# A change to a kernel

A Trainium2 kernel in Tile for eight cores. Each change is traced through the code before it is run; then its result is given, and at the end why.

## The inputs

From the reference program:

~~~python
kernel_name = 'mk_flamingo_gated_d1_seqx_r4_60c537'
~~~

The reference program's inputs, by name, type and shape, before any split over the cores:

~~~text
x: bfloat16 [4, 512, 256]
ctx_512: bfloat16 [4, 512, 128]
g_xattn: bfloat16 [1]
g_ffn: bfloat16 [1]
L0_xattn_Wk: bfloat16 [256, 256]
L0_xattn_bk: bfloat16 [256]
L0_xattn_Wq: bfloat16 [256, 256]
L0_xattn_bq: bfloat16 [256]
L0_xattn_Wv: bfloat16 [256, 256]
L0_xattn_bv: bfloat16 [256]
L0_xattn_Wck: bfloat16 [128, 256]
L0_xattn_bck: bfloat16 [256]
L0_xattn_Wcq: bfloat16 [256, 256]
L0_xattn_bcq: bfloat16 [256]
L0_xattn_Wcv: bfloat16 [128, 256]
L0_xattn_bcv: bfloat16 [256]
L0_xattn_Wp: bfloat16 [256, 256]
L0_xattn_bp: bfloat16 [256]
L0_ffn_Wg: bfloat16 [256, 8]
L0_ffn_Ws1: bfloat16 [256, 512]
L0_ffn_Ws3: bfloat16 [256, 512]
L0_ffn_Ws2: bfloat16 [512, 256]
L0_ffn_We1: bfloat16 [8, 256, 512]
L0_ffn_We3: bfloat16 [8, 256, 512]
L0_ffn_We2: bfloat16 [8, 512, 256]
~~~

## The kernel

This version passes the check below.

~~~python
from contextlib import ExitStack
import concourse.bass as bass
import concourse.tile as tile
from concourse import mybir
from concourse.masks import make_identity
BF = mybir.dt.bfloat16
HF = mybir.dt.float16
F32 = mybir.dt.float32
I32 = mybir.dt.int32
AF = mybir.ActivationFunctionType
OP = mybir.AluOpType
AX = mybir.AxisListType
ds = bass.ds
EPS = 1e-5
def input_shard_spec():
    return {
        "x": (("core_a", "core_b"), None, None),
        "ctx_512": (("core_a", "core_b"), None, None),
    }
def kernel(tc, ins, outs):
    nc = tc.nc
    x, ctx = ins["x"][:], ins["ctx_512"][:]
    out = outs[0][:]
    pid = nc.partition_id()
    par = pid % 2
    W = {k.replace("L0_xattn_", "").replace("L0_ffn_", ""): v[:] for k, v in ins.items()}
    with (
        tc.sbuf_pool(name="const", bufs=1) as cp,
        tc.sbuf_pool(name="work", bufs=1) as wp,
        tc.sbuf_pool(name="rot", bufs=3) as rp,
    ):
        def ctile(shape, dt, name):
            return cp.tile(shape, dt, name=name)
        stack = ExitStack()
        stack.enter_context(tc.manual_schedule())
        pp = stack.enter_context(tc.psum_pool(name="ps", bufs=1))
        def big(shape, dt, name):
            return pp.tile(shape, dt, name=name, tag="big", bufs=3)
        xs = ctile([128, 4, 256], BF, "xs")
        xv = x[0].rearrange("(j p) d -> p j d", p=128)
        cs = ctile([128, 4, 128], BF, "cs")
        nc.sync.dma_start(out=xs[:, 0:2], in_=xv[:, 0:2])
        nc.scalar.dma_start(out=xs[:, 2:4], in_=xv[:, 2:4])
        nc.sync.dma_start(out=cs[:], in_=ctx[0].rearrange("(j p) d -> p j d", p=128))
        def loadw(name, kt, n, eng):
            t = ctile([128, kt, n], BF, "w" + name)
            eng.dma_start(out=t[:], in_=W[name].rearrange("(k p) n -> p k n", p=128))
            return t
        wck = loadw("Wck", 1, 256, nc.scalar)
        wcv = loadw("Wcv", 1, 256, nc.scalar)
        wcq = loadw("Wcq", 2, 256, nc.sync)
        wq = loadw("Wq", 2, 256, nc.sync)
        wk = loadw("Wk", 2, 256, nc.sync)
        wv = loadw("Wv", 2, 256, nc.sync)
        xo = ctile([128, 2, 256], BF, "xo")
        xov = x[0].rearrange("(q s t p) d -> t s p q d", q=2, s=2, t=2, p=64)
        for s in range(2):
            nc.sync.dma_start(out=xo[64 * s:64 * s + 64], in_=xov[ds(par, 1), s].rearrange("t p q d -> (t p) q d"))
        wpj = loadw("Wp", 2, 256, nc.sync)
        wg = loadw("Wg", 2, 8, nc.sync)
        w1, w3, w2 = [None] * 9, [None] * 9, [None] * 9
        for e in range(9):
            if e == 0:
                s1, s3, s2 = W["Ws1"], W["Ws3"], W["Ws2"]
            else:
                s1, s3, s2 = W["We1"][e - 1], W["We3"][e - 1], W["We2"][e - 1]
            w1[e] = ctile([128, 2, 512], BF, f"w1_{e}")
            w3[e] = ctile([128, 2, 512], BF, f"w3_{e}")
            w2[e] = ctile([128, 4, 256], BF, f"w2_{e}")
            nc.sync.dma_start(out=w1[e][:], in_=s1.rearrange("(k p) n -> p k n", p=128))
            nc.sync.dma_start(out=w3[e][:], in_=s3.rearrange("(k p) n -> p k n", p=128))
            nc.sync.dma_start(out=w2[e][:], in_=s2.rearrange("(k p) n -> p k n", p=128))
        wz = ctile([128, 512], HF, "wz")
        nc.vector.memset(wz[:], 0.0)
        epst = ctile([128, 1], F32, "epst")
        nc.vector.memset(epst[:], EPS)
        dume = ctile([128, 1], F32, "dume")
        nc.scalar.activation(dume[:], epst[:], AF.Exp)
        mhalf = ctile([128, 4], F32, "mhalf")
        nc.vector.memset(mhalf[:], -0.5)
        ones_row = ctile([1, 256], HF, "ones_row")
        nc.vector.memset(ones_row[:], 1.0)
        identb = ctile([128, 128], BF, "identb")
        ident = ctile([128, 128], HF, "ident")
        for t in (identb, ident):
            nc.gpsimd.memset(t[:], 0.0)
            nc.gpsimd.affine_select(out=t[:], in_=t[:], compare_op=OP.not_equal, fill=1.0, base=0, pattern=[[-1, 128]], channel_multiplier=1)
        pm_i = ctile([128, 2], I32, "pm_i")
        nc.gpsimd.iota(pm_i[:], pattern=[[0, 2]], base=0, channel_multiplier=1)
        qcol = ctile([128, 2, 2], BF, "qcol")
        for i, n in enumerate(["bcq", "bq"]):
            nc.gpsimd.dma_start(out=qcol[:, i], in_=W[n].rearrange("(m p) -> p m", p=128), allow_slow_non_contiguous=True)
        va = wp.tile([128, 4, 16, 17], HF, name="va")
        vca = wp.tile([128, 4, 16, 17], HF, name="vca")
        nc.gpsimd.memset(vca[:, :, :, 16:17], 1.0)
        nc.gpsimd.memset(va[:, :, :, 16:17], 1.0)
        warm = pp.tile([128, 512], F32, name="warm", tag="acc1")
        def keep_warm(n):
            for _ in range(n):
                nc.tensor.matmul(warm[:], wz[:, 0:128], wz[:], start=True, stop=True)
        keep_warm(8)
        def ln_stats(src, n, tagp, tiles=False):
            st = wp.tile([128, n, 6], F32, name=tagp + "st")
            mv = wp.tile([128, n, 2], F32, name=tagp + "mv")
            ve = wp.tile([128, n], F32, name=tagp + "ve")
            rs = wp.tile([128, n], F32, name=tagp + "rs")
            for j in range(n):
                nc.vector.bn_stats(st[:, j], src[j] if tiles else src[:, j])
            for j in range(n):
                nc.vector.bn_aggr(mv[:, j], st[:, j])
            nc.vector.tensor_scalar(ve[:], mv[:, :, 1], EPS, None, op0=OP.add)
            nc.gpsimd.tensor_tensor(rs[:], ve[:], mhalf[:, 0:n], op=OP.pow)
            return mv, rs
        def ln_apply(dst, src, j, mv, rs, eng):
            eng.tensor_scalar(dst[:, j], src[:, j], mv[:, j, 0:1], rs[:, j:j + 1], op0=OP.subtract, op1=OP.mult)
        xn = wp.tile([128, 4, 256], HF, name="xn")
        xnT = wp.tile([128, 2, 4, 128], HF, name="xnT")
        cT = wp.tile([128, 4, 128], BF, name="cT")
        kT = wp.tile([128, 2, 512], HF, name="kT")
        kcT = wp.tile([128, 2, 512], HF, name="kcT")
        qm = wp.tile([128, 2, 2, 256], HF, name="qm")
        qcm = wp.tile([128, 2, 2, 256], HF, name="qcm")
        tpc = big([128, 4, 128], BF, "tpc")
        for j in range(4):
            nc.tensor.transpose(tpc[:, j], cs[:, j], identb[:])
        keep_warm(2)
        nc.scalar.copy(cT[:], tpc[:])
        pkc = big([128, 2, 512], F32, "pkc")
        for m in range(2):
            nc.tensor.matmul(pkc[:, m], wck[:, 0, 128 * m:128 * m + 128], cT[:].rearrange("p j t -> p (j t)"), start=True, stop=True)
        pmb = ctile([128, 2], I32, "pmb")
        nc.vector.tensor_scalar(pmb[:], pm_i[:], 4, 1, op0=OP.logical_shift_right, op1=OP.bitwise_and)
        pm = ctile([128, 2], F32, "pm")
        nc.vector.tensor_scalar(pm[:, 0:1], pmb[:, 0:1], 0.0, None, op0=OP.is_equal)
        nc.vector.tensor_scalar(pm[:, 1:2], pmb[:, 1:2], 1.0, None, op0=OP.is_equal)
        mv1, rs1 = ln_stats(xs, 4, "a")
        tri = ctile([128, 128], BF, "tri")
        nc.gpsimd.memset(tri[:], 1.0)
        nc.gpsimd.affine_select(out=tri[:], in_=tri[:], compare_op=OP.is_ge, fill=0.0, base=0, pattern=[[1, 128]], channel_multiplier=-1)
        mask = tri[:, ds(par * 64, 64)]
        podd = {kb: [wp.tile([128, 2, 2, 256], BF, name=f"pod{kb}{i}") for i in range(2)] for kb in (1, 3)}
        for kb in (1, 3):
            for i in range(2):
                nc.gpsimd.memset(podd[kb][i][:, :, :, 64 * kb - 64:64 * kb], 0.0)
        gcol = ctile([128, 2], BF, "gcol")
        nc.gpsimd.dma_start(out=gcol[:, 0:1], in_=W["g_xattn"].unsqueeze(0).to_broadcast([128, 1]), allow_slow_non_contiguous=True)
        nc.gpsimd.dma_start(out=gcol[:, 1:2], in_=W["g_ffn"].unsqueeze(0).to_broadcast([128, 1]), allow_slow_non_contiguous=True)
        bcol = ctile([128, 2, 2], BF, "bcol")
        for i, n in enumerate(["bv", "bcv"]):
            nc.gpsimd.dma_start(out=bcol[:, i, :], in_=W[n].rearrange("(m p) -> p m", p=128), allow_slow_non_contiguous=True)
        bprow = ctile([1, 256], BF, "bprow")
        nc.gpsimd.dma_start(out=bprow[:], in_=W["bp"].unsqueeze(0))
        nc.scalar.copy(kcT[:], pkc[:])
        pvc = big([128, 4, 256], F32, "pvc")
        for j in range(4):
            nc.tensor.matmul(pvc[:, j], cT[:, j], wcv[:, 0], start=True, stop=True)
        keep_warm(2)
        for j in range(4):
            ln_apply(xn, xs, j, mv1, rs1, nc.vector)
        for jj in range(2):
            tpx = pp.tile([128, 2, 2, 128], HF, name="tpx0", tag="acc0") if jj == 0 else big([128, 2, 2, 128], HF, "tpx1")
            for j in range(2):
                for k in range(2):
                    nc.tensor.transpose(tpx[:, k, j], xn[:, 2 * jj + j, 128 * k:128 * k + 128], ident[:])
            (nc.vector.tensor_copy if jj == 1 else nc.scalar.copy)(xnT[:, :, 2 * jj:2 * jj + 2], tpx[:])
        nc.scalar.copy(vca[:, 0:2, :, 0:16], pvc[:, 0:2].rearrange("p j (h d) -> p j h d", h=16))
        nc.scalar.copy(vca[:, 2:4, :, 0:16], pvc[:, 2:4].rearrange("p j (h d) -> p j h d", h=16))
        def qmm(w, bi, m, p):
            for k in range(2):
                nc.tensor.matmul(p, w[:, k, 128 * m:128 * m + 128], xnT[:, k, :, ds(par * 64, 64)], start=(k == 0), stop=(k == 1))
        def qevac(dst, bi, m, p):
            nc.vector.scalar_tensor_tensor(dst[:, :, m], p.unsqueeze(1).to_broadcast([128, 2, 256]), qcolf[:, bi, m:m + 1], pm[:].unsqueeze(2).to_broadcast([128, 2, 256]), op0=OP.add, op1=OP.mult)
        qcolf = ctile([128, 2, 2], F32, "qcolf")
        nc.vector.tensor_copy(qcolf[:], qcol[:])
        pqc = big([128, 2, 512], F32, "pqc")
        for m in range(2):
            qmm(wcq, 0, m, pqc[:, m, 0:256])
        pqs = pp.tile([128, 2, 256], F32, name="pqs", tag="acc1")
        for m in range(2):
            qmm(wq, 1, m, pqs[:, m])
        for m in range(2):
            qevac(qcm, 0, m, pqc[:, m, 0:256])
        tg = ctile([128, 2], F32, "tg")
        def kmm(m, k, p):
            nc.tensor.matmul(p, wk[:, k, 128 * m:128 * m + 128], xnT[:, k].rearrange("p j t -> p (j t)"), start=(k == 0), stop=(k == 1))
        pk0 = big([128, 512], F32, "pk0")
        for k in range(2):
            kmm(0, k, pk0[:])
        nc.scalar.copy(kT[:, 0], pk0[:])
        late = {}
        def kproj1(k):
            if k == 0:
                late["k"] = pp.tile([128, 512], F32, name="pk1", tag="acc1")
            kmm(1, k, late["k"][:])
            if k == 1:
                nc.vector.tensor_copy(kT[:, 1], late["k"][:])
        def vproj(j):
            if j % 2 == 0:
                late["v"] = pp.tile([128, 2, 256], F32, name="pv", tag="acc1")
            p = late["v"]
            for k in range(2):
                nc.tensor.matmul(p[:, j % 2], xnT[:, k, j], wv[:, k], start=(k == 0), stop=(k == 1))
            if j % 2:
                nc.vector.tensor_copy(va[:, j - 1:j + 1, :, 0:16], p[:].rearrange("p j (h d) -> p j h d", h=16))
        for m in range(2):
            qevac(qm, 1, m, pqs[:, m])
        hooks = {i: [] for i in range(33)}
        for j in range(4):
            hooks[j].append(lambda j=j: vproj(j))
        for k in range(2):
            hooks[17 + k].append(lambda k=k: kproj1(k))
        yc = wp.tile([128, 2, 2, 2, 128], HF, name="yc")
        rall = wp.tile([128, 4, 2, 8], F32, name="rall")
        steps = [(m, ty, kb, gp) for m in range(2) for ty in range(2) for kb in range(4) for gp in range(2)]
        scs, accs = {}, {}
        def scores(i):
            m, ty, kb, gp = steps[i]
            lo = 64 * kb if ty == 1 else 0
            n = 256 - lo
            sc = scs[i] = big([128, 2, 512], F32, "sc")
            kk, qq = (kcT, qcm) if ty == 0 else (kT, qm)
            for pr in range(2):
                for g in range(2):
                    r0 = 32 * (2 * gp + g)
                    nc.tensor.matmul(sc[:, g, pr * n:pr * n + n], kk[r0:r0 + 32, m, 128 * kb:128 * kb + 128], qq[r0:r0 + 32, pr, m, lo:256], start=(pr == 0), stop=(pr == 1), skip_group_check=True)
        def softmax_pv(i):
            m, ty, kb, gp = steps[i]
            lo = 64 * kb if ty == 1 else 0
            n = 256 - lo
            sc = scs.pop(i)
            if kb == 0 and gp == 0:
                acc = accs[ty] = pp.tile([128, 2, 8, 17], F32, name=f"acc{ty}", tag=f"acc{ty}")
                nc.tensor.matmul(acc[:].rearrange("p a b c -> p (a b c)"), ident[:], wz[:, 0:272], start=True, stop=False, skip_group_check=True)
            acc = accs[ty]
            if ty == 1 and kb % 2:
                P = podd[kb][gp]
            else:
                P = rp.tile([128, 2, 2, 256], BF, name="P", bufs=4)
            nc.scalar.activation(P[:, :, :, lo:256], sc[:, :, 0:2 * n].rearrange("p g (r q) -> p g r q", r=2), AF.Exp, scale=0.25)
            if ty == 1:
                pd = P[:, :, :, lo:lo + 64].rearrange("p g r q -> p (g r) q")
                nc.vector.tensor_tensor(pd, pd, mask.unsqueeze(1).to_broadcast([128, 4, 64]), op=OP.mult)
            for g in range(2):
                for pr in range(2):
                    hh = (2 * gp + g) * 2 + pr
                    vv = (vca if ty == 0 else va)[:, kb, 8 * m + hh, :]
                    for qt in range(lo // 128, 2):
                        nc.tensor.matmul(acc[:, qt, hh, :], P[:, g, pr, 128 * qt:128 * qt + 128], vv, start=False, stop=(kb == 3), skip_group_check=True)
        def normalise(m, ty):
            acc = accs[ty]
            r = rall[:, 2 * m + ty]
            nc.vector.reciprocal(r, acc[:, :, :, 16])
            yv = yc[:, m, ty].rearrange("p q (a b) -> p q a b", a=8)
            nc.vector.tensor_tensor(yv, acc[:, :, :, 0:16], r.unsqueeze(3).to_broadcast([128, 2, 8, 16]), op=OP.mult)
        yT = wp.tile([128, 2, 256], HF, name="yT")
        def ytmm(p, m, ty, qt, first, last):
            nc.tensor.matmul(p, yc[:, m, ty, qt], ident[:], start=first, stop=last, skip_group_check=True)
        def ytrans0():
            t = pp.tile([128, 2, 128], F32, name="ty", tag="acc1")
            for qt in range(2):
                for ty in range(2):
                    ytmm(t[:, qt], 0, ty, qt, ty == 0, ty == 1)
            nc.vector.tensor_copy(yT[:, 0].rearrange("p (a b) -> p a b", a=2), t[:])
        def proj_start(qt):
            po[qt] = pp.tile([128, 256], F32, name="po0", tag="acc0") if qt == 0 else big([128, 256], F32, "po1")
            nc.tensor.matmul(po[qt][:], identb[:], xo[:, qt], start=True, stop=False)
        def proj(qt, m):
            nc.tensor.matmul(po[qt][:], yT[:, m, 128 * qt:128 * qt + 128], wps[:, m], start=False, stop=(m == 1))
        def ytrans1(qt):
            t1[qt] = big([128, 128], F32, f"ty{qt}")
            ytmm(t1[qt][:], 1, 0, qt, True, False)
        po, t1 = {}, {}
        brow = wp.tile([1, 256], HF, name="brow")
        bvs = ctile([128, 2], HF, "bvs")
        wps = ctile([128, 2, 256], HF, "wps")
        tf3 = ctile([128, 1], F32, "tf3")
        def hook_g():
            nc.scalar.activation(tg[:], gcol[:], AF.Exp, scale=2.0)
            nc.vector.tensor_scalar(tg[:], tg[:], 1.0, None, op0=OP.add)
            nc.vector.reciprocal(tg[:], tg[:])
            nc.vector.tensor_scalar(tg[:], tg[:], -2.0, 1.0, op0=OP.mult, op1=OP.add)
            nc.vector.tensor_scalar(tf3[:], tg[:, 1:2], 1.0 / 3.0, None, op0=OP.mult)
            nc.gpsimd.tensor_scalar(wps[:], wpj[:], tg[:, 0:1], None, op0=OP.mult)
            nc.vector.tensor_tensor(bvs[:], bcol[:, 0], bcol[:, 1], op=OP.add)
        def hook_b():
            pb = pp.tile([1, 256], F32, name="pb", tag="acc1")
            for k in range(2):
                nc.tensor.matmul(pb[:], bvs[:, k:k + 1], wps[:, k], start=(k == 0), stop=(k == 1))
            nc.vector.scalar_tensor_tensor(brow[:], bprow[:], tg[0:1, 0:1], pb[:], op0=OP.mult, op1=OP.add)
        hooks[10].append(lambda: normalise(0, 0))
        hooks[12].append(hook_g)
        hooks[16].append(lambda: normalise(0, 1))
        hooks[20].append(ytrans0)
        hooks[22].append(hook_b)
        hooks[26].append(lambda: normalise(1, 0))
        hooks[27].append(lambda: proj_start(0))
        hooks[28].append(lambda: proj(0, 0))
        hooks[30].append(lambda: proj_start(1))
        hooks[30].append(lambda: proj(1, 0))
        hooks[31].append(lambda: ytrans1(0))
        scores(0)
        scores(1)
        for i in range(32):
            if i + 2 < 32:
                scores(i + 2)
            for hk in hooks[i]:
                hk()
            softmax_pv(i)
        x1 = wp.tile([128, 2, 256], F32, name="x1")
        xn2 = wp.tile([128, 2, 256], HF, name="xn2")
        xT2 = wp.tile([128, 2, 256], HF, name="xT2")
        gw = wp.tile([128, 2, 8], F32, name="gw")
        nc.scalar.activation(dume[:], epst[:], AF.Silu)
        ytrans1(1)
        for qt in range(2):
            nc.tensor.matmul(po[qt][:], ones_row[:, 0:128], brow[:], start=False, stop=False)
        r = rall[:, 3]
        nc.vector.reciprocal(r, accs[1][:, :, :, 16])
        for qt in range(2):
            yv = yc[:, 1, 1, qt].rearrange("p (a b) -> p a b", a=8)
            nc.vector.tensor_tensor(yv, accs[1][:, qt, :, 0:16], r[:, qt].unsqueeze(2).to_broadcast([128, 8, 16]), op=OP.mult)
        for qt in range(2):
            ytmm(t1[qt][:], 1, 1, qt, False, True)
            (nc.scalar.copy if qt else nc.vector.tensor_copy)(yT[:, 1, 128 * qt:128 * qt + 128], t1[qt][:])
        for qt in range(2):
            proj(qt, 1)
        warm2 = pp.tile([128, 512], F32, name="warm2", tag="acc1")
        for _ in range(4):
            nc.tensor.matmul(warm2[:], wz[:, 0:128], wz[:], start=True, stop=True)
        mv2, rs2 = ln_stats([po[0][:], po[1][:]], 2, "b", True)
        tx = [big([128, 2, 128], HF, f"tx{i}") for i in range(2)]
        nb2 = wp.tile([128, 1], F32, name="nb2")
        nc.vector.scalar_tensor_tensor(nb2[:], mv2[:, 1, 0:1], -1.0, rs2[:, 1:2], op0=OP.mult, op1=OP.mult)
        nc.vector.tensor_scalar(xn2[:, 0], po[0][:], mv2[:, 0, 0:1], rs2[:, 0:1], op0=OP.subtract, op1=OP.mult)
        nc.scalar.activation(xn2[:, 1], po[1][:], AF.Identity, scale=rs2[:, 1:2], bias=nb2[:])
        for qt in range(2):
            for k in range(2):
                nc.tensor.transpose(tx[qt][:, k], xn2[:, qt, 128 * k:128 * k + 128], ident[:])
        nc.vector.tensor_copy(xT2[:, :, 0:128], tx[0][:])
        nc.scalar.copy(xT2[:, :, 128:256], tx[1][:])
        pg = big([128, 2, 8], F32, "pg")
        for qt in range(2):
            for k in range(2):
                nc.tensor.matmul(pg[:, qt], xT2[:, k, 128 * qt:128 * qt + 128], wg[:, k], start=(k == 0), stop=(k == 1))
        sg = wp.tile([128, 2, 8], F32, name="sg")
        nc.scalar.activation(sg[:], pg[:], AF.Tanh, scale=0.5)
        for qt in range(2):
            nc.scalar.copy(x1[:, qt], po[qt][:])
        nc.vector.tensor_scalar(sg[:], sg[:], 0.5, 0.5, op0=OP.mult, op1=OP.add)
        for qt in range(2):
            t8 = wp.tile([128, 8], F32, name=f"t8{qt}")
            nc.vector.max(t8[:], sg[:, qt])
            msk = wp.tile([128, 8], F32, name=f"msk{qt}")
            nc.vector.tensor_scalar(msk[:], sg[:, qt], t8[:, 1:2], None, op0=OP.is_ge)
            nc.vector.tensor_tensor(msk[:], msk[:], sg[:, qt], op=OP.mult)
            sm = wp.tile([128, 1], F32, name=f"sm{qt}")
            nc.vector.tensor_tensor(sm[:], t8[:, 0:1], t8[:, 1:2], op=OP.add)
            nc.vector.reciprocal(sm[:], sm[:])
            nc.vector.tensor_scalar(gw[:, qt], msk[:], sm[:], None, op0=OP.mult)
        stack.close()
        accm = wp.tile([128, 2, 256], F32, name="accm")
        with tc.psum_pool(name="ps4", bufs=2) as pp:
            for e in range(9):
                h = rp.tile([128, 4, 256], HF, name="h")
                for c2 in range(2):
                    p1 = pp.tile([128, 2, 256], F32, name="p1")
                    p3 = pp.tile([128, 2, 256], F32, name="p3")
                    for ci in range(2):
                        c = 2 * c2 + ci
                        for k in range(2):
                            nc.tensor.matmul(p1[:, ci], w1[e][:, k, 128 * c:128 * c + 128], xT2[:, k], start=(k == 0), stop=(k == 1))
                    for ci in range(2):
                        c = 2 * c2 + ci
                        for k in range(2):
                            nc.tensor.matmul(p3[:, ci], w3[e][:, k, 128 * c:128 * c + 128], xT2[:, k], start=(k == 0), stop=(k == 1))
                    s = rp.tile([128, 2, 256], F32, name="s")
                    nc.scalar.activation(s[:], p1[:], AF.Silu)
                    nc.vector.tensor_tensor(h[:, 2 * c2:2 * c2 + 2], s[:], p3[:], op=OP.mult)
                p2 = pp.tile([128, 2, 256], F32, name="p2")
                for qt in range(2):
                    for c in range(4):
                        nc.tensor.matmul(p2[:, qt], h[:, c, 128 * qt:128 * qt + 128], w2[e][:, c], start=(c == 0), stop=(c == 3))
                if e == 0:
                    nc.vector.tensor_copy(accm[:], p2[:])
                else:
                    for qt in range(2):
                        nc.vector.scalar_tensor_tensor(accm[:, qt], p2[:, qt], gw[:, qt, e - 1:e], accm[:, qt], op0=OP.mult, op1=OP.add)
        mine = wp.tile([128, 512], BF, name="mine")
        nc.vector.scalar_tensor_tensor(mine[:], accm[:].rearrange("p a b -> p (a b)"), tf3[:], x1[:].rearrange("p a b -> p (a b)"), op0=OP.mult, op1=OP.add)
        every = wp.tile([128, 8, 512], BF, name="every")
        with tc.collective(replica_groups=[list(range(8))], shared_outs=[every[:]], sems=1) as cc:
            (recv,) = cc.sems
            cc.remote_dma_broadcast_einops(every[:], mine[:], remote_sem=recv, repeat="R p f -> S p R f")
            cc.wait_inc(recv, 16, acquire=[every[:]])
        ov = out.rearrange("b (q s t p) d -> s t p b q d", q=2, s=2, t=2, p=64)
        ev = every[:].rearrange("p (b t) (q d) -> p t b q d", t=2, q=2)
        engs = [nc.sync, nc.scalar]
        for s in range(2):
            for t in range(2):
                for q in range(2):
                    engs[t].dma_start(out=ov[s, t, :, :, q], in_=ev[64 * s:64 * s + 64, t, :, q])
~~~

## The check

Each version is built for the chip and then run in the instruction-level simulator with its race detector on. The run must end, and the outputs must be finite and agree with the reference within bounds. A version can fail by a data race, a semaphore race, a deadlock, NaN or inf, wrong values, a read of memory that it has not written, or a refusal by the build. The simulator fills memory that was never written with NaN and refuses most reads of bytes that still belong to an earlier tile. Tile gives a tile its slot at its first write; tiles of one tag take their slots in the order in which the code first writes them, while other ready work may be reordered; a deadlock over slots is found when the kernel is built.

## Change 1, to the kernel above

~~~diff
--- before.py
+++ after.py
@@ -1,7 +1,8 @@
 from contextlib import ExitStack
 import concourse.bass as bass
 import concourse.tile as tile
-from concourse import mybir
+from concourse import dve_ops, mybir
+from concourse.expressions import RuntimeValue
 from concourse.masks import make_identity
 BF = mybir.dt.bfloat16
 HF = mybir.dt.float16
@@ -33,7 +34,8 @@
             return cp.tile(shape, dt, name=name)
         stack = ExitStack()
         stack.enter_context(tc.manual_schedule())
-        pp = stack.enter_context(tc.psum_pool(name="ps", bufs=1))
+        ppool = ExitStack()
+        pp = ppool.enter_context(tc.psum_pool(name="ps", bufs=1))
         def big(shape, dt, name):
             return pp.tile(shape, dt, name=name, tag="big", bufs=3)
         xs = ctile([128, 4, 256], BF, "xs")
@@ -53,9 +55,7 @@
         wk = loadw("Wk", 2, 256, nc.sync)
         wv = loadw("Wv", 2, 256, nc.sync)
         xo = ctile([128, 2, 256], BF, "xo")
-        xov = x[0].rearrange("(q s t p) d -> t s p q d", q=2, s=2, t=2, p=64)
-        for s in range(2):
-            nc.sync.dma_start(out=xo[64 * s:64 * s + 64], in_=xov[ds(par, 1), s].rearrange("t p q d -> (t p) q d"))
+        nc.sync.dma_start(out=xo[:], in_=x[0].rearrange("(q p t) d -> t p q d", q=2, t=2)[ds(par, 1)].rearrange("t p q d -> (t p) q d"))
         wpj = loadw("Wp", 2, 256, nc.sync)
         wg = loadw("Wg", 2, 8, nc.sync)
         w1, w3, w2 = [None] * 9, [None] * 9, [None] * 9
@@ -99,7 +99,7 @@
             for _ in range(n):
                 nc.tensor.matmul(warm[:], wz[:, 0:128], wz[:], start=True, stop=True)
         keep_warm(8)
-        def ln_stats(src, n, tagp, tiles=False):
+        def ln_stats(src, n, tagp, tiles=False, wp=wp):
             st = wp.tile([128, n, 6], F32, name=tagp + "st")
             mv = wp.tile([128, n, 2], F32, name=tagp + "mv")
             ve = wp.tile([128, n], F32, name=tagp + "ve")
@@ -137,11 +137,22 @@
         tri = ctile([128, 128], BF, "tri")
         nc.gpsimd.memset(tri[:], 1.0)
         nc.gpsimd.affine_select(out=tri[:], in_=tri[:], compare_op=OP.is_ge, fill=0.0, base=0, pattern=[[1, 128]], channel_multiplier=-1)
-        mask = tri[:, ds(par * 64, 64)]
+        mask = tri[:].rearrange("k (q t) -> k t q", t=2)[:, ds(par, 1), :]
         podd = {kb: [wp.tile([128, 2, 2, 256], BF, name=f"pod{kb}{i}") for i in range(2)] for kb in (1, 3)}
         for kb in (1, 3):
             for i in range(2):
                 nc.gpsimd.memset(podd[kb][i][:, :, :, 64 * kb - 64:64 * kb], 0.0)
+        ustr = ctile([128, 128], HF, "ustr")
+        nc.gpsimd.memset(ustr[:], 1.0)
+        nc.gpsimd.affine_select(out=ustr[:], in_=ustr[:], compare_op=OP.is_gt, fill=0.0, base=0, pattern=[[1, 128]], channel_multiplier=-1)
+        ones_sq = ctile([128, 128], HF, "ones_sq")
+        nc.gpsimd.memset(ones_sq[:], 1.0)
+        iotaf = ctile([128, 513], HF, "iotaf")
+        nc.gpsimd.iota(iotaf[:], pattern=[[1, 513]], base=0, channel_multiplier=0, allow_small_or_imprecise_dtypes=True)
+        iota8 = ctile([128, 8], F32, "iota8")
+        nc.gpsimd.iota(iota8[:], pattern=[[1, 8]], base=0, channel_multiplier=0, allow_small_or_imprecise_dtypes=True)
+        ones8 = ctile([128, 8], F32, "ones8")
+        nc.gpsimd.memset(ones8[:], 1.0)
         gcol = ctile([128, 2], BF, "gcol")
         nc.gpsimd.dma_start(out=gcol[:, 0:1], in_=W["g_xattn"].unsqueeze(0).to_broadcast([128, 1]), allow_slow_non_contiguous=True)
         nc.gpsimd.dma_start(out=gcol[:, 1:2], in_=W["g_ffn"].unsqueeze(0).to_broadcast([128, 1]), allow_slow_non_contiguous=True)
@@ -167,7 +178,7 @@
         nc.scalar.copy(vca[:, 2:4, :, 0:16], pvc[:, 2:4].rearrange("p j (h d) -> p j h d", h=16))
         def qmm(w, bi, m, p):
             for k in range(2):
-                nc.tensor.matmul(p, w[:, k, 128 * m:128 * m + 128], xnT[:, k, :, ds(par * 64, 64)], start=(k == 0), stop=(k == 1))
+                nc.tensor.matmul(p, w[:, k, 128 * m:128 * m + 128], xnT[:, k].rearrange("p j (i t) -> p t (j i)", t=2)[:, ds(par, 1), :], start=(k == 0), stop=(k == 1))
         def qevac(dst, bi, m, p):
             nc.vector.scalar_tensor_tensor(dst[:, :, m], p.unsqueeze(1).to_broadcast([128, 2, 256]), qcolf[:, bi, m:m + 1], pm[:].unsqueeze(2).to_broadcast([128, 2, 256]), op0=OP.add, op1=OP.mult)
         qcolf = ctile([128, 2, 2], F32, "qcolf")
@@ -209,6 +220,237 @@
             hooks[j].append(lambda j=j: vproj(j))
         for k in range(2):
             hooks[17 + k].append(lambda k=k: kproj1(k))
+        cni = wp.tile([1, 8], I32, name="cni")
+        ofi = wp.tile([1, 8], I32, name="ofi")
+        def shape_loader(eng):
+            nm = eng.engine.name
+            regs = [eng.alloc_register(f"cnt{nm}{i}") for i in range(8)]
+            one = eng.alloc_register(f"one{nm}")
+            eng.reg_mov(one, 1)
+            sh = [eng.shape_register(i) for i in range(8)]
+            two = []
+            if eng is nc.scalar:
+                st, nn = eng.alloc_register("st256"), eng.alloc_register("n2")
+                eng.reg_mov(st, 256)
+                eng.reg_mov(nn, 2)
+                two = [(st, nn)]
+            def load(i):
+                eng.load(regs[i:i + 4], cni[0:1, i:i + 4])
+                for r in range(i, i + 4):
+                    eng.move_shape([sh[r]], [[(one, regs[r])] + two])
+            return sh, load
+        psh, pload = shape_loader(nc.tensor)
+        vsh, vload = shape_loader(nc.vector)
+        ash, aload = shape_loader(nc.scalar)
+        aofr = [nc.scalar.alloc_register(f"yoff{i}") for i in range(8)]
+        aof = [RuntimeValue.of_register_unchecked(r, min_val=0, max_val=512) for r in aofr]
+        lmin = wp.tile([1, 1], F32, name="lmin")
+        flag = wp.tile([1, 1], I32, name="flag")
+        okg = wp.tile([128, 64], F32, name="okg")
+        okl = wp.tile([128, 64], F32, name="okl")
+        okh = wp.tile([128, 64], HF, name="okh")
+        state = {}
+        def ffn(po, big, close_psum, scope, sp, mine, fast):
+            x1 = sp.tile([128, 2, 256], F32, name="x1")
+            xn2 = sp.tile([128, 2, 256], HF, name="xn2")
+            xT2 = sp.tile([128, 2, 256], HF, name="xT2")
+            mv2, rs2 = ln_stats([po[0][:], po[1][:]], 2, "b", True, sp)
+            tx = [big([128, 2, 128], HF, f"tx{i}") for i in range(2)]
+            nb2 = sp.tile([128, 1], F32, name="nb2")
+            nc.vector.scalar_tensor_tensor(nb2[:], mv2[:, 1, 0:1], -1.0, rs2[:, 1:2], op0=OP.mult, op1=OP.mult)
+            nc.vector.tensor_scalar(xn2[:, 0], po[0][:], mv2[:, 0, 0:1], rs2[:, 0:1], op0=OP.subtract, op1=OP.mult)
+            nc.scalar.activation(xn2[:, 1], po[1][:], AF.Identity, scale=rs2[:, 1:2], bias=nb2[:])
+            for qt in range(2):
+                for k in range(2):
+                    nc.tensor.transpose(tx[qt][:, k], xn2[:, qt, 128 * k:128 * k + 128], ident[:])
+            nc.vector.tensor_copy(xT2[:, :, 0:128], tx[0][:])
+            nc.scalar.copy(xT2[:, :, 128:256], tx[1][:])
+            pg = big([128, 2, 8], F32, "pg")
+            for qt in range(2):
+                for k in range(2):
+                    nc.tensor.matmul(pg[:, qt], xT2[:, k, 128 * qt:128 * qt + 128], wg[:, k], start=(k == 0), stop=(k == 1))
+            for qt in range(2):
+                nc.scalar.copy(x1[:, qt], po[qt][:])
+            lg = sp.tile([128, 2, 8], F32, name="lg")
+            t8 = sp.tile([128, 2, 8], F32, name="t8")
+            ix = sp.tile([128, 2, 8], mybir.dt.uint32, name="ix")
+            oh = sp.tile([128, 2, 2, 8], HF, name="oh")
+            mk = sp.tile([128, 2, 8], HF, name="mk")
+            rm = sp.tile([128, 2, 8], F32, name="rm")
+            nc.vector.tensor_copy(lg[:], pg[:])
+            for qt in range(2):
+                nc.vector.max(t8[:, qt], lg[:, qt])
+            for qt in range(2):
+                nc.vector.max_index(ix[:, qt], t8[:, qt], lg[:, qt])
+            nc.vector.tensor_tensor(oh[:], ix[:, :, 0:2].unsqueeze(3).to_broadcast([128, 2, 2, 8]), iota8[:].unsqueeze(1).unsqueeze(1).to_broadcast([128, 2, 2, 8]), op=OP.is_equal)
+            nc.vector.tensor_tensor(mk[:], oh[:, :, 0], oh[:, :, 1], op=OP.add)
+            close_psum()
+            pm_ = scope.enter_context(tc.psum_pool(name="psm", bufs=1, reuse_waits="tile"))
+            def bank(shape, dt, name, tag, bufs=1):
+                return pm_.tile(shape, dt, name=name, tag=tag, bufs=bufs)
+            def gate_up(e, xg, c2, sr):
+                p1 = bank([128, 2, 256], F32, "p1", "p1", 2)
+                p3 = bank([128, 2, 256], F32, "p3", "p3", 2)
+                dyn = (lambda ap: ap) if sr is None else (lambda ap: ap.shape_from_register(sr))
+                for p, w in ((p1, w1[e]), (p3, w3[e])):
+                    for ci in range(2):
+                        c = 2 * c2 + ci
+                        for k in range(2):
+                            nc.tensor.matmul(dyn(p[:, ci]), w[:, k, 128 * c:128 * c + 128], dyn(xg[:, k]), start=(k == 0), stop=(k == 1), skip_group_check=True)
+                return p1, p3
+            def act_mul(e, c2, p1, p3, h):
+                s = rp.tile([128, 2, 256], F32, name="s", bufs=3)
+                ho = h[:, 2 * c2:2 * c2 + 2]
+                if e == 0:
+                    nc.scalar.activation(s[:], p1[:], AF.Silu)
+                    nc.vector.tensor_tensor(ho, s[:], p3[:], op=OP.mult)
+                else:
+                    a, v = ash[e - 1], vsh[e - 1]
+                    nc.scalar.activation(s[:].shape_from_register(a), p1[:].shape_from_register(a), AF.Silu)
+                    for ci in range(2):
+                        nc.vector.custom_op(dve_ops.TENSOR_MUL_SAT, out=ho[:, ci].shape_from_register(v), in0=s[:, ci].shape_from_register(v), in1=p3[:, ci].shape_from_register(v), s0=3.0e38, s1=-3.0e38)
+            oneh, xgs, hs = {}, {}, {}
+            def onehot(e):
+                if e >= 8:
+                    return
+                P = oneh[e] = rp.tile([128, 2, 256], BF, name="ohe", bufs=4)
+                for qt in range(2):
+                    nc.vector.tensor_scalar(P[:, qt], iotaf[:, 1:257], rm[:, qt, e:e + 1], None, op0=OP.is_equal)
+            def gather(e):
+                if e >= 8:
+                    return
+                p = bank([128, 2, 256], F32, "pxg", "xg", 2)
+                P = oneh.pop(e)
+                for k in range(2):
+                    for qt in range(2):
+                        nc.tensor.matmul(p[:, k].shape_from_register(psh[e]), xn2[:, qt, 128 * k:128 * k + 128], P[:, qt].shape_from_register(psh[e]), start=(qt == 0), stop=(qt == 1), skip_group_check=True)
+                xgs[e] = p
+            def xg_evac(e):
+                if e >= 8:
+                    return
+                p = xgs[e]
+                xg = xgs[e] = rp.tile([128, 2, 256], BF, name="xg", bufs=4)
+                for k in range(2):
+                    nc.vector.tensor_copy(xg[:, k].shape_from_register(vsh[e]), p[:, k].shape_from_register(vsh[e]))
+            h0 = sp.tile([128, 4, 256], HF, name="h0")
+            g0 = gate_up(0, xT2, 0, None)
+            rk = bank([128, 88], F32, "rk", "xg", 2)
+            nc.tensor.matmul(rk[:, 0:8], ustr[:], mk[:, 0], start=True, stop=True)
+            nc.tensor.matmul(rk[:, 8:16], ustr[:], mk[:, 1], start=True, stop=False)
+            nc.tensor.matmul(rk[:, 8:16], ones_sq[:], mk[:, 0], start=False, stop=True)
+            nc.tensor.matmul(rk[:, 16:24], ones_sq[:], mk[:, 0], start=True, stop=False)
+            nc.tensor.matmul(rk[:, 16:24], ones_sq[:], mk[:, 1], start=False, stop=True)
+            nc.tensor.matmul(rk[:, 24:88], ones_sq[:], okh[:], start=True, stop=True)
+            g1 = gate_up(0, xT2, 1, None)
+            act_mul(0, 0, *g0, h0)
+            nc.vector.scalar_tensor_tensor(rm[:], rk[:, 0:16].rearrange("p (q e) -> p q e", q=2), 1.0, mk[:], op0=OP.add, op1=OP.mult)
+            nc.vector.tensor_scalar(cni[:], rk[0:1, 16:24], 1.0, None, op0=OP.max)
+            onehot(0)
+            rks = sp.tile([128, 88], F32, name="rks")
+            nc.vector.tensor_copy(rks[:], rk[:])
+            vload(0)
+            pload(0)
+            p2s = [bank([128, 2, 256], F32, f"p2{i}", f"p2{i}") for i in range(2)]
+            for i in range(2):
+                nc.tensor.matmul(p2s[i][:], wz[:, 0:128], wz[:], start=True, stop=True, skip_group_check=True)
+            act_mul(0, 1, *g1, h0)
+            aload(0)
+            onehot(1)
+            gather(0)
+            xg_evac(0)
+            onehot(2)
+            gather(1)
+            xg_evac(1)
+            vload(4)
+            pload(4)
+            onehot(3)
+            inc = sp.tile([128, 8], F32, name="inc")
+            go = sp.tile([128, 2, 8], F32, name="go")
+            pr = sp.tile([128, 2, 2, 8], F32, name="pr")
+            sl = sp.tile([128, 2, 2], F32, name="sl")
+            sg = sp.tile([128, 2, 2], F32, name="sg")
+            sm = sp.tile([128, 2], F32, name="sm")
+            nc.scalar.activation(sg[:], t8[:, :, 0:2], AF.Tanh, scale=0.5)
+            g = nc.gpsimd
+            nc.vector.tensor_tensor_scan(inc[:], ones8[:], rks[:, 16:24], 0.0, OP.mult, OP.add)
+            g.tensor_tensor(inc[:], inc[:], rks[:, 16:24], op=OP.subtract)
+            g.tensor_copy(ofi[:], inc[0:1])
+            g.tensor_tensor(go[:], rks[:, 0:16].rearrange("p (q e) -> p q e", q=2), inc[:].unsqueeze(1).to_broadcast([128, 2, 8]), op=OP.add)
+            g.tensor_tensor(pr[:], oh[:], go[:].unsqueeze(2).to_broadcast([128, 2, 2, 8]), op=OP.mult)
+            Pw = sp.tile([128, 2, 2, 512], HF, name="Pw")
+            PwT = sp.tile([128, 4, 256], HF, name="PwT")
+            def slots(i):
+                if i == 0:
+                    nc.vector.tensor_reduce(sl[:], pr[:], axis=AX.X, op=OP.add)
+                    nc.vector.tensor_scalar(sg[:], sg[:], 0.5, 0.5, op0=OP.mult, op1=OP.add)
+                    nc.vector.tensor_tensor(sm[:], sg[:, :, 0], sg[:, :, 1], op=OP.add)
+                    nc.vector.reciprocal(sm[:], sm[:])
+                    nc.vector.tensor_tensor(sg[:], sg[:], sm[:].unsqueeze(2).to_broadcast([128, 2, 2]), op=OP.mult)
+                elif i < 5:
+                    qt, k = divmod(i - 1, 2)
+                    nc.vector.tensor_scalar(Pw[:, qt, k], iotaf[:, 0:512], sl[:, qt, k:k + 1], sg[:, qt, k:k + 1], op0=OP.is_equal, op1=OP.mult)
+                    if k == 1:
+                        g.tensor_tensor(Pw[:, qt, 0], Pw[:, qt, 0], Pw[:, qt, 1], op=OP.add)
+                elif i == 5:
+                    nc.vector.tensor_reduce(lmin[:], rks[0:1, 24:88], axis=AX.X, op=OP.min)
+                    nc.vector.tensor_scalar(flag[:], lmin[:], 127.5, None, op0=OP.is_lt)
+                elif i == 6 and fast:
+                    state["unsafe"] = nc.values_load(flag[:])
+            ycomp = sp.tile([128, 2, 768], HF, name="ycomp")
+            def down(e):
+                h = hs.pop(e)
+                for d in range(2):
+                    p2 = p2s[(e + d) % 2 if e == 7 else e % 2]
+                    for c in range(4):
+                        nc.tensor.matmul(p2[:, d].shape_from_register(psh[e]), w2[e + 1][:, c, 128 * d:128 * d + 128], h[:, c].shape_from_register(psh[e]), start=(c == 0), stop=(c == 3), skip_group_check=True)
+                    if e == 7:
+                        nc.scalar.copy(ycomp[:, d, ds(aof[e], 256)], p2[:, d])
+                if e < 7:
+                    nc.scalar.copy(ycomp[:, :, ds(aof[e], 256)], p2[:])
+            for e in range(8):
+                h = hs[e] = rp.tile([128, 4, 256], BF, name="h")
+                xg = xgs.pop(e)
+                for c2 in range(2):
+                    gu = gate_up(e + 1, xg, c2, psh[e])
+                    act_mul(e + 1, c2, *gu, h)
+                    if c2 == 0:
+                        gather(e + 2)
+                        xg_evac(e + 2)
+                        if e == 0:
+                            aload(4)
+                            for i in range(0, 8, 4):
+                                nc.scalar.load(aofr[i:i + 4], ofi[0:1, i:i + 4])
+                onehot(e + 4)
+                slots(e)
+                if e > 0:
+                    down(e - 1)
+                if e == 6:
+                    ptw = bank([128, 4, 256], HF, "ptw", "xg", 2)
+                    for b in range(4):
+                        for qt in range(2):
+                            nc.tensor.transpose(ptw[:, b, 128 * qt:128 * qt + 128], Pw[:, qt, 0, 128 * b:128 * b + 128], ident[:])
+                    nc.vector.tensor_copy(PwT[:], ptw[:])
+            pout = [bank([128, 256], F32, f"pout{qt}", "xg", 2) for qt in range(2)]
+            for qt in range(2):
+                nc.tensor.matmul(pout[qt][:], wz[:, 0:128], wz[:, 0:256], start=True, stop=False, skip_group_check=True)
+            def shared_down(qt):
+                for c in range(4):
+                    nc.tensor.matmul(pout[qt][:], h0[:, c, 128 * qt:128 * qt + 128], w2[0][:, c], start=False, stop=False, skip_group_check=True)
+            shared_down(0)
+            down(7)
+            shared_down(1)
+            ysl = sp.tile([128, 2, 4, 128], HF, name="ysl")
+            for d in range(2):
+                pty = bank([128, 4, 128], HF, "pty", "p1", 2)
+                for b in range(4):
+                    nc.tensor.transpose(pty[:, b], ycomp[:, d, 128 * b:128 * b + 128], ident[:])
+                nc.vector.tensor_copy(ysl[:, d], pty[:])
+            for d in range(2):
+                for qt in range(2):
+                    for b in range(4):
+                        nc.tensor.matmul(pout[qt][:, 128 * d:128 * d + 128], PwT[:, b, 128 * qt:128 * qt + 128], ysl[:, d, b], start=False, stop=(b == 3), skip_group_check=True)
+            for qt in range(2):
+                nc.vector.scalar_tensor_tensor(mine[qt][:], pout[qt][:], tf3[:], x1[:, qt], op0=OP.mult, op1=OP.add)
         yc = wp.tile([128, 2, 2, 2, 128], HF, name="yc")
         rall = wp.tile([128, 4, 2, 8], F32, name="rall")
         steps = [(m, ty, kb, gp) for m in range(2) for ty in range(2) for kb in range(4) for gp in range(2)]
@@ -239,7 +481,7 @@
             nc.scalar.activation(P[:, :, :, lo:256], sc[:, :, 0:2 * n].rearrange("p g (r q) -> p g r q", r=2), AF.Exp, scale=0.25)
             if ty == 1:
                 pd = P[:, :, :, lo:lo + 64].rearrange("p g r q -> p (g r) q")
-                nc.vector.tensor_tensor(pd, pd, mask.unsqueeze(1).to_broadcast([128, 4, 64]), op=OP.mult)
+                nc.vector.tensor_tensor(pd, pd, mask.to_broadcast([128, 4, 64]), op=OP.mult)
             for g in range(2):
                 for pr in range(2):
                     hh = (2 * gp + g) * 2 + pr
@@ -306,10 +548,6 @@
             for hk in hooks[i]:
                 hk()
             softmax_pv(i)
-        x1 = wp.tile([128, 2, 256], F32, name="x1")
-        xn2 = wp.tile([128, 2, 256], HF, name="xn2")
-        xT2 = wp.tile([128, 2, 256], HF, name="xT2")
-        gw = wp.tile([128, 2, 8], F32, name="gw")
         nc.scalar.activation(dume[:], epst[:], AF.Silu)
         ytrans1(1)
         for qt in range(2):
@@ -325,77 +563,82 @@
         for qt in range(2):
             proj(qt, 1)
         warm2 = pp.tile([128, 512], F32, name="warm2", tag="acc1")
-        for _ in range(4):
-            nc.tensor.matmul(warm2[:], wz[:, 0:128], wz[:], start=True, stop=True)
-        mv2, rs2 = ln_stats([po[0][:], po[1][:]], 2, "b", True)
-        tx = [big([128, 2, 128], HF, f"tx{i}") for i in range(2)]
-        nb2 = wp.tile([128, 1], F32, name="nb2")
-        nc.vector.scalar_tensor_tensor(nb2[:], mv2[:, 1, 0:1], -1.0, rs2[:, 1:2], op0=OP.mult, op1=OP.mult)
-        nc.vector.tensor_scalar(xn2[:, 0], po[0][:], mv2[:, 0, 0:1], rs2[:, 0:1], op0=OP.subtract, op1=OP.mult)
-        nc.scalar.activation(xn2[:, 1], po[1][:], AF.Identity, scale=rs2[:, 1:2], bias=nb2[:])
-        for qt in range(2):
-            for k in range(2):
-                nc.tensor.transpose(tx[qt][:, k], xn2[:, qt, 128 * k:128 * k + 128], ident[:])
-        nc.vector.tensor_copy(xT2[:, :, 0:128], tx[0][:])
-        nc.scalar.copy(xT2[:, :, 128:256], tx[1][:])
-        pg = big([128, 2, 8], F32, "pg")
-        for qt in range(2):
-            for k in range(2):
-                nc.tensor.matmul(pg[:, qt], xT2[:, k, 128 * qt:128 * qt + 128], wg[:, k], start=(k == 0), stop=(k == 1))
-        sg = wp.tile([128, 2, 8], F32, name="sg")
-        nc.scalar.activation(sg[:], pg[:], AF.Tanh, scale=0.5)
-        for qt in range(2):
-            nc.scalar.copy(x1[:, qt], po[qt][:])
-        nc.vector.tensor_scalar(sg[:], sg[:], 0.5, 0.5, op0=OP.mult, op1=OP.add)
-        for qt in range(2):
-            t8 = wp.tile([128, 8], F32, name=f"t8{qt}")
-            nc.vector.max(t8[:], sg[:, qt])
-            msk = wp.tile([128, 8], F32, name=f"msk{qt}")
-            nc.vector.tensor_scalar(msk[:], sg[:, qt], t8[:, 1:2], None, op0=OP.is_ge)
-            nc.vector.tensor_tensor(msk[:], msk[:], sg[:, qt], op=OP.mult)
-            sm = wp.tile([128, 1], F32, name=f"sm{qt}")
-            nc.vector.tensor_tensor(sm[:], t8[:, 0:1], t8[:, 1:2], op=OP.add)
-            nc.vector.reciprocal(sm[:], sm[:])
-            nc.vector.tensor_scalar(gw[:, qt], msk[:], sm[:], None, op0=OP.mult)
+        def keep_warm2(n):
+            for _ in range(n):
+                nc.tensor.matmul(warm2[:], wz[:, 0:128], wz[:], start=True, stop=True)
+        keep_warm2(6)
+        rf = rall[:].rearrange("p a b c -> p (a b c)")
+        nc.gpsimd.tensor_scalar(okg[:], rf, 1e-20, None, op0=OP.is_ge)
+        nc.gpsimd.tensor_scalar(okl[:], rf, 1e20, None, op0=OP.is_le)
+        nc.gpsimd.tensor_tensor(okh[:], okg[:], okl[:], op=OP.mult)
+        mine = [wp.tile([128, 256], BF, name=f"mine{qt}") for qt in range(2)]
+        with ExitStack() as scope:
+            ffn(po, big, ppool.close, scope, wp, mine, True)
+        with tc.If(state["unsafe"] > 0, preferred_fallthrough_block=False), ExitStack() as scope:
+            sp = scope.enter_context(tc.sbuf_pool(name="slow", bufs=1))
+            pool2 = ExitStack()
+            ps = pool2.enter_context(tc.psum_pool(name="pslow", bufs=1))
+            pv2 = sp.tile([128, 2], F32, name="pv2")
+            nc.gpsimd.iota(pv2[:], pattern=[[1, 2]], base=0, channel_multiplier=0, allow_small_or_imprecise_dtypes=True)
+            see, hid = [], []
+            for qt in range(2):
+                ik = sp.tile([128, 512], F32, name=f"ik{qt}")
+                nc.gpsimd.iota(ik[:], pattern=[[1, 512]], base=-256 * qt, channel_multiplier=-2, allow_small_or_imprecise_dtypes=True)
+                c = sp.tile([128, 512], F32, name=f"see{qt}")
+                d = sp.tile([128, 512], F32, name=f"hid{qt}")
+                nc.vector.tensor_scalar(c[:], ik[:], pv2[:, ds(par, 1)], None, op0=OP.is_le)
+                nc.vector.tensor_scalar(d[:], c[:], 1.0, 1e30, op0=OP.subtract, op1=OP.mult)
+                see.append(c)
+                hid.append(d)
+            for ty in range(2):
+                kk, qq, vv = (kcT, qcm, vca) if ty == 0 else (kT, qm, va)
+                for m in range(2):
+                    for hh in range(8):
+                        r0, prt = 32 * (hh // 2), hh % 2
+                        for qt in range(2):
+                            sc = ps.tile([128, 512], F32, name="sc", bufs=2)
+                            nc.tensor.matmul(sc[:], qq[r0:r0 + 32, prt, m, 128 * qt:128 * qt + 128], kk[r0:r0 + 32, m, :], start=True, stop=True)
+                            src = sc
+                            if ty == 1:
+                                src = rp.tile([128, 512], F32, name="ssc", bufs=2)
+                                nc.vector.tensor_tensor(src[:], sc[:], see[qt][:], op=OP.mult)
+                                nc.vector.tensor_tensor(src[:], src[:], hid[qt][:], op=OP.add)
+                            mx = rp.tile([128, 1], F32, name="mx", bufs=2)
+                            nc.vector.tensor_reduce(mx[:], src[:], axis=AX.X, op=OP.max)
+                            nc.vector.tensor_scalar(mx[:], mx[:], -0.25, None, op0=OP.mult)
+                            pe = rp.tile([128, 512], BF, name="pe", bufs=2)
+                            nc.scalar.activation(pe[:], src[:], AF.Exp, scale=0.25, bias=mx[:])
+                            pt = ps.tile([128, 4, 128], BF, name="pt", bufs=2)
+                            for kb in range(4):
+                                nc.tensor.transpose(pt[:, kb], pe[:, 128 * kb:128 * kb + 128], identb[:])
+                            pts = rp.tile([128, 4, 128], BF, name="pts", bufs=2)
+                            nc.vector.tensor_copy(pts[:], pt[:])
+                            ac = ps.tile([128, 17], F32, name="ac", bufs=2)
+                            for kb in range(4):
+                                nc.tensor.matmul(ac[:], pts[:, kb], vv[:, kb, 8 * m + hh, :], start=(kb == 0), stop=(kb == 3))
+                            rr = rp.tile([128, 1], F32, name="rr", bufs=2)
+                            nc.vector.reciprocal(rr[:], ac[:, 16:17])
+                            nc.vector.tensor_scalar(yc[:, m, ty, qt, 16 * hh:16 * hh + 16], ac[:, 0:16], rr[:], None, op0=OP.mult)
+            po2 = [ps.tile([128, 256], F32, name=f"po{qt}", tag=("sc", "pt")[qt], bufs=2) for qt in range(2)]
+            for m in range(2):
+                t = ps.tile([128, 2, 128], F32, name="ty", tag="ac", bufs=2)
+                for qt in range(2):
+                    for ty in range(2):
+                        ytmm(t[:, qt], m, ty, qt, ty == 0, ty == 1)
+                nc.vector.tensor_copy(yT[:, m].rearrange("p (a b) -> p a b", a=2), t[:])
+            for qt in range(2):
+                nc.tensor.matmul(po2[qt][:], identb[:], xo[:, qt], start=True, stop=False)
+                nc.tensor.matmul(po2[qt][:], ones_row[:, 0:128], brow[:], start=False, stop=False)
+                for m in range(2):
+                    nc.tensor.matmul(po2[qt][:], yT[:, m, 128 * qt:128 * qt + 128], wps[:, m], start=False, stop=(m == 1))
+            ffn(po2, lambda shape, dt, name: ps.tile(shape, dt, name=name, tag="ac", bufs=2), pool2.close, scope, sp, mine, False)
         stack.close()
-        accm = wp.tile([128, 2, 256], F32, name="accm")
-        with tc.psum_pool(name="ps4", bufs=2) as pp:
-            for e in range(9):
-                h = rp.tile([128, 4, 256], HF, name="h")
-                for c2 in range(2):
-                    p1 = pp.tile([128, 2, 256], F32, name="p1")
-                    p3 = pp.tile([128, 2, 256], F32, name="p3")
-                    for ci in range(2):
-                        c = 2 * c2 + ci
-                        for k in range(2):
-                            nc.tensor.matmul(p1[:, ci], w1[e][:, k, 128 * c:128 * c + 128], xT2[:, k], start=(k == 0), stop=(k == 1))
-                    for ci in range(2):
-                        c = 2 * c2 + ci
-                        for k in range(2):
-                            nc.tensor.matmul(p3[:, ci], w3[e][:, k, 128 * c:128 * c + 128], xT2[:, k], start=(k == 0), stop=(k == 1))
-                    s = rp.tile([128, 2, 256], F32, name="s")
-                    nc.scalar.activation(s[:], p1[:], AF.Silu)
-                    nc.vector.tensor_tensor(h[:, 2 * c2:2 * c2 + 2], s[:], p3[:], op=OP.mult)
-                p2 = pp.tile([128, 2, 256], F32, name="p2")
-                for qt in range(2):
-                    for c in range(4):
-                        nc.tensor.matmul(p2[:, qt], h[:, c, 128 * qt:128 * qt + 128], w2[e][:, c], start=(c == 0), stop=(c == 3))
-                if e == 0:
-                    nc.vector.tensor_copy(accm[:], p2[:])
-                else:
-                    for qt in range(2):
-                        nc.vector.scalar_tensor_tensor(accm[:, qt], p2[:, qt], gw[:, qt, e - 1:e], accm[:, qt], op0=OP.mult, op1=OP.add)
-        mine = wp.tile([128, 512], BF, name="mine")
-        nc.vector.scalar_tensor_tensor(mine[:], accm[:].rearrange("p a b -> p (a b)"), tf3[:], x1[:].rearrange("p a b -> p (a b)"), op0=OP.mult, op1=OP.add)
-        every = wp.tile([128, 8, 512], BF, name="every")
-        with tc.collective(replica_groups=[list(range(8))], shared_outs=[every[:]], sems=1) as cc:
-            (recv,) = cc.sems
-            cc.remote_dma_broadcast_einops(every[:], mine[:], remote_sem=recv, repeat="R p f -> S p R f")
-            cc.wait_inc(recv, 16, acquire=[every[:]])
-        ov = out.rearrange("b (q s t p) d -> s t p b q d", q=2, s=2, t=2, p=64)
-        ev = every[:].rearrange("p (b t) (q d) -> p t b q d", t=2, q=2)
-        engs = [nc.sync, nc.scalar]
-        for s in range(2):
-            for t in range(2):
-                for q in range(2):
-                    engs[t].dma_start(out=ov[s, t, :, :, q], in_=ev[64 * s:64 * s + 64, t, :, q])
+        every = [wp.tile([128, 8, 256], BF, name=f"every{q}") for q in range(2)]
+        with tc.collective(replica_groups=[list(range(8))], shared_outs=[every[0][:], every[1][:]], sems=2) as cc:
+            for q in range(2):
+                cc.remote_dma_broadcast_einops(every[q][:], mine[q][:], remote_sem=cc.sems[q], repeat="R p f -> S p R f")
+            for q in range(2):
+                cc.wait_inc(cc.sems[q], 16, acquire=[every[q][:]])
+        ov = out.rearrange("b (q p t) d -> q p b (t d)", q=2, t=2)
+        for q, eng in ((0, nc.sync), (1, nc.scalar)):
+            eng.dma_start(out=ov[q], in_=every[q][:].rearrange("p (b t) d -> p b (t d)", t=2))
~~~

### Trace

1. The diff, hunk by hunk.
 - Imports of `dve_ops` and `RuntimeValue`. The PSUM pool `ps` moves to its own `ppool`.
 - `xo` is loaded by one DMA, so each core now owns tokens of one parity. `mask` and the moving operand of `qmm` follow with a stride-2 slice.
 - `ln_stats` takes `wp`. New constants: `ustr`, `ones_sq`, `iotaf`, `iota8`, `ones8`.
 - Shape registers on PE, DVE and ACT, loaded from `cni`, and offset registers `aofr`, loaded from `ofi`.
 - `ffn`: routed experts over compacted tokens, in pool `psm` (tags p1, p3, xg with 2 slots each, and p20, p21).
 - A flag from `rall`, and a slow attention plus `ffn` inside `tc.If`.
 - Two `mine` and `every` tiles, two semaphores, two output DMAs.

2. Token layout. `(q p t) d -> t p q d` gives token 256q+2p+t. In `qmm`, `p j (i t) -> p t (j i)` takes token 128j+2i+t to column 64j+i. With j=2q+j', that column is 128q+(64j'+i), so p=64j'+i and the token is 256q+2p+t. The two agree. The strides of j and i are 128 and 2, and 128=64·2, so `(j i)` merges. In `(t p)` of `xo`, t has stride 256 and p 512, which would not merge at a larger count, but `ds(par, 1)` leaves t with count 1. The merged dimension is then simply p; how the builder treats a count of 1 is not printed.

3. Does the causal mask still match? Query column 64kb+i is token 128kb+2i+par, and key row k is token 128kb+k. `tri[k, q]` is 1 for q>=k, and the slice picks q=2i+par, so the comparison is exact. The slice is [128,1,64], which broadcasts to [128,4,64]. The zeroed parts of `podd` concern whole 64-column halves and stay right.

4. PSUM space. `ps` holds three two-bank `big` slots plus acc0 and acc1: 8 banks. `psm` holds p1 2, p3 2, xg 2, p20 and p21: 8 banks. `ppool.close` comes before `psm`, after the code has issued the last readers of `po` (the `x1` copies) and of `pg` (the `lg` copy). The slow path has sc, pt and ac at two slots each, 6 banks, and closes them through `pool2.close` before its own `psm`. `ptw` is 4·256·2=2048 B, exactly one bank. SBUF grows too, beside 54 KiB of expert weights.

5. Ranks. `ustr[p,q]=1` for q>p, so `rk[:, 0:8]` counts earlier selections in qt 0. `rk[:, 8:16]` adds all of qt 0 to earlier ones in qt 1. Columns 16:24 are totals. Each group of the shared bank finishes before the next `start=True`. By the Trainium skill's PSUM page such a start clears bits over the bank and keeps the data, so finished columns survive. `rm` is rank+1 or 0, and `iotaf[:, 1:257]` holds 1..256, exact in fp16. Unselected tokens match nothing.

6. Are shape registers set before use? PE: `pload(0)` precedes `gather(0)`, and `pload(4)` precedes `gather(4)` at e=2. DVE: `vload(0)` precedes `xg_evac(0)`, and `vload(4)` precedes the loop. ACT: `aload(0)` precedes the first routed activation, and `aload(4)` is issued at e=0 while `ash[4]` is first used at e=4. `aofr` is loaded at e=0 and first used by `down(0)` at e=1. The registers read `cni`, written on DVE, and `ofi`, written on GpSimd. Both are tiles, so these reads have a tracked writer. Counts are clamped to at least 1.

7. Could partial widths expose unwritten bytes? Take an expert with n tokens. `gather` writes n columns of `p`, `xg_evac` copies n, `gate_up` reads n and writes n of each half. The ACT shape is (step 1, n) and (step 256, 2), matching both halves of `p1` and `s`. The product writes n of `h`, and `down` reads n. Only the copy of `p2` reads all 256 columns; `nc.tensor.matmul(p2s[i][:], wz[:, 0:128], wz[:], ...)` filled all 512 with zero first, so the tail is zero or an older expert's finite value.

8. Do those tails reach the result? `ycomp` is written at offset off_e over 256 columns on ACT in order e=0..7, so each later copy overwrites the previous tail from off_{e+1}. Expert 0's copy writes 0..255. The sum of counts is 512 and count_7<=256, so off_7>=256 and the last copy reaches column 512 or beyond. Columns 0:512 are all written, none by a wrong expert. The largest end is 512+256=768, the tile's width. An empty expert's copy is overwritten by the next one; an empty expert 7 writes from 512, outside the read.

9. Slot numbers and return path. `inc` becomes an exclusive sum, `go` is rank plus offset, and `pr` masked by `oh` sums to a single slot. `Pw` places the normalised sigmoid weight there. The tanh form followed by 0.5 and 0.5 is the sigmoid, and choosing top two on logits gives the same order. `ycomp` is [d, slot], `pty` turns it to [slot, d], and `PwT` to [slot, token], so `pout` sums weighted outputs over the shared expert. `pout` starts with a zero matmul over all 256 columns, setting the bits for later additions.

10. Slot deadlock? Tag xg in order: rk, pxg0..pxg7, ptw, pout0, pout1. pxg1 needs rk released; `rm`, `cni` and `rks` read it on DVE before `xg_evac(0)`. pxg(e+2) needs pxg(e), evacuated earlier in DVE order. pxg7 comes at e=5, ptw at e=6. pout1 waits on ptw, copied before. p1 and p3 rotate over two with `act_mul` after each pair. `ohe` has four slots, and `onehot(4)` at e=0 reuses the slot `gather(0)` read. `h` has three slots, two live. No cycle appears.

11. Engines and operands. `custom_op` reads one SBUF and one PSUM tensor, within the one-PSUM-input rule of the Trainium skill's PSUM page. GpSimd takes `rks`, the SBUF copy, never `rk`. Its cross-tile ops stay on the same partitions, and `inc[0:1]` lies on partition 0. PSUM writes are fp32 matmuls or fp16 transposes with contiguous even runs. `TENSOR_MUL_SAT` itself is not printed.

12. The branch. `okh` is 1 where the reciprocal denominators are sane, so the matmul gives 128 per column and `flag` is 0 when `lmin` is at least 127.5. `values_load` at e=6 follows the write at e=5. The slow path rewrites `yc`, `yT` and `mine`, all from the enclosing pool, and its `iota` mask k-2p-256qt<=par is consistent. Does it reload stale offsets? `ffn` loads the registers again; whether cached address values survive is not shown, and ordinary inputs should not enter this path.

13. Exchange. Each q has its own semaphore, its own wait of 16, and its own `every[q]`. The output view `q p b (t d)` pairs rank 2b+t with token 256q+2p+t, matching step 2. Waits precede the stores through `acquire`. This closes.

14. Weighing. No fault follows from the printed lines. The riskiest access is the full-width read of `p2` into `ycomp`; the zero matmul and the overwrite order close it. What remains is unseen builder behaviour: the count-1 merge, shape registers and the branch. A pass is forecast.

Verdict before the run: it passes the check (chance of passing: 77 in 100).

### Result

The version passed the check.

## Why change 1 passed

A near version read memory that it had not written, or went out of bounds:

~~~text
concourse.bass_interp.WorkerFailure: Worker process crashed during simulation: 1 (exit code 1), 2 (exit code 1), 3 (exit code 1), 4 (exit code 1), 5 (exit code 1), 6 (exit code 1), 7 (exit code 1), 8 (exit code 1)
Worker 1 raised RuntimeError: Attempt to read data for psum tensor rk_960 (id: 61) accessed memory that's potentially conflicting with
- sc_832 (line 40, id: 50)
(The other workers' errors are in this exception's `raised`, and on stderr.)
~~~

From that version to this one:

~~~diff
--- before.py
+++ after.py
@@ -341,5 +341,5 @@
             nc.tensor.matmul(rk[:, 16:24], ones_sq[:], mk[:, 0], start=True, stop=False)
             nc.tensor.matmul(rk[:, 16:24], ones_sq[:], mk[:, 1], start=False, stop=True)
-            nc.tensor.matmul(rk[0:1, 24:88], ones_sq[:, 0:1], okh[:], start=True, stop=True)
+            nc.tensor.matmul(rk[:, 24:88], ones_sq[:], okh[:], start=True, stop=True)
             g1 = gate_up(0, xT2, 1, None)
             act_mul(0, 0, *g0, h0)
~~~

The place that could most easily have broken is the read of the whole tile `rk`: `nc.vector.tensor_copy(rks[:], rk[:])` takes 88 columns on 128 partitions, so every one needs an earlier write. The matmuls into `rk[:, 0:8]`, `rk[:, 8:16]` and `rk[:, 16:24]` fill columns 0 to 23 on all partitions. The last 64 columns come from `nc.tensor.matmul(rk[:, 24:88], ones_sq[:], okh[:], start=True, stop=True)`, whose 128-column stationary operand also fills all partitions.

The near version wrote `rk[0:1, 24:88]` with `ones_sq[:, 0:1]`: one partition. Partitions 1 to 127 of columns 24:88 were never written for this tile, yet the copy read them. The message names `rk_960` as the tile read and `sc_832` as the conflicting tile, an attention score tile of the closed pool `ps`. It does not name the reading instruction, but the code leaves only this full copy: the other reads of `rk` stay inside columns 0 to 23, which both versions write on all partitions.

The deciding rule, stated with the check and shown by the message, is that most reads of bytes still belonging to an earlier tile are refused, this copy's among them. The consumer of these columns, `rks[0:1, 24:88]`, uses partition 0 only, so the near version's stale values would not have reached `flag`; that is read from the code, not run.

On a chip. No chip run of this version is shown, and a pass in the simulator leaves that open.

The trace in hindsight. The forecast was right. Its reasons were incomplete: step 5 covers columns 0:24 and step 12 only the value "128 per column"; no step compares the full copy into `rks` with what is written in columns 24:88. Step 7 asked the right question, but for the expert buffers, and step 14 ranked `p2` as the riskiest read.

Step 11 is false in "fp32 matmuls or fp16 transposes": the slow path's `pt` is a `BF` tile, written by transposes with `identb`.

The pass settles that the build accepts the count-1 merge of step 2, the shape registers and `TENSOR_MUL_SAT`. Steps 2, 11 and 12 left unseen builder behaviour open; whether the slow arm ran is not shown.

To carry over. When a PSUM tile is filled in pieces by several matmuls and then copied whole, check that the pieces cover every partition and every column of the copy, even where later code uses only one partition.
